# A change to a kernel

A Trainium2 kernel in raw Bass. Each change is traced through the code before it is run; then its result is given, and at the end why.

## The inputs

From the reference program:

~~~python
kernel_name = 'mk_gnn_preln_d4_gnn_r8_113cc4'
~~~

The reference program's inputs, by name, type and shape:

~~~text
x: float32 [12500, 64]
src: int32 [400000]
dst: int32 [400000]
edge_weight: float32 [400000]
L0_gnn_W1: float32 [128, 64]
L0_gnn_b1: float32 [64]
L0_gnn_W2: float32 [64, 64]
L0_gnn_b2: float32 [64]
L1_gnn_W: float32 [64, 64]
L1_gnn_b: float32 [64]
L2_gnn_W1: float32 [128, 64]
L2_gnn_b1: float32 [64]
L2_gnn_W2: float32 [128, 64]
L2_gnn_b2: float32 [64]
L3_gnn_W_self: float32 [64, 64]
L3_gnn_b_self: float32 [64]
L3_gnn_W_neigh: float32 [64, 64]
L3_gnn_b_neigh: float32 [64]
~~~

## The kernel

This version passes the check below. Parts that the changes do not touch are left out, as marked.

~~~python
import concourse.bass as bass
from concourse import mybir
from contextlib import ExitStack
N, E, D = 12500, 400000, 64
P = 128
TILES = -(-N // P)
ROWS = P * TILES
LANE = E // P
K = 25
R = 5
BLOCKS = LANE // K
# ... lines 12 to 18 stand in the diff
BEYOND = 2.0 * E
def build(nc, x, src, dst, edge_weight, l0_w1, l0_b1, l0_w2, l0_b2, l1_w, l1_b,
          l2_w1, l2_b1, l2_w2, l2_b2, l3_ws, l3_bs, l3_wn, l3_bn, out):
    f32, bf16, i32 = mybir.dt.float32, mybir.dt.bfloat16, mybir.dt.int32
    ALU, ACT, AX = mybir.AluOpType, mybir.ActivationFunctionType, mybir.AxisListType
    assert N <= ROWS and E == P * LANE and LANE == K * R * ITERS and BLOCKS == R * ITERS
    ctx = ExitStack()
    with ctx:
        def sb(name, shape, dt=f32):
            return ctx.enter_context(nc.sbuf_tensor(name, shape, dt))
# ... lines 29 to 31 left out
        def sem(name):
            if name not in sems:
                sems[name] = ctx.enter_context(nc.semaphore(name))
            return sems[name]
        def dram(name, shape, dt=f32):
            return nc.dram_tensor(name, shape, dt).ap()
        tab_edge_a = dram("tab_edge_a", (ROWS, D))
        tab_edge_b = dram("tab_edge_b", (ROWS, D))
# ... lines 40 to 42 left out
        tab_last = dram("tab_last", (ROWS, D))
        edge_rows = dram("edge_rows", (E, D))
        first_rows = dram("first_rows", (E, D))
        accs = [dram(f"acc{k}", (ROWS + P, D)) for k in range(ACC_SETS * ACC_PER_SET)]
        X = sb("X", [P, TILES, D])
        HM = sb("HM", [P, TILES, 2 * D])
        H, M = HM[:, :, 0:D], HM[:, :, D:2 * D]
        dst_f = sb("dst_f", [P, LANE])
        limit = dst_f
        keep = sb("keep", [P, LANE])
        ring = sb("ring", [P, R, K, D])
        fill = sb("fill", [P, R, K, D])
# ... lines 55 to 61 left out
        dup2 = sb("dup2", [P, K])
        dupjunk = sb("dupjunk", [P, 2, 4, P], bf16)
        hT = sb("hT", [P, 2, 512])
# ... lines 65 to 72 stand in the diff
        iota_i = sb("iota_i", [P, P], i32)
        iota_b = sb("iota_b", [P, P], bf16)
        colp_i = sb("colp_i", [P, 2], i32)
        lane0 = sb("lane0", [P, 1])
        spare = sb("spare", [P, 1])
        ones = sb("ones", [P, TILES])
        w_ab = sb("w_ab", [D, 2 * D])
        w_diag = sb("w_diag", [P, P])
# ... lines 81 to 86 stand in the diff
        stat = {n: sb("stat_" + n, [P, TILES]) for n in
                ("mean", "var", "rstd", "deg", "has", "incl", "nsrc", "ndst", "inv", "tmp")}
        eps = sb("eps", [P, 1])
        start_i = sb("start_i", [P, TILES], i32)
        end_i = sb("end_i", [P, TILES], i32)
        fix_i = sb("fix_i", [P, 1], i32)
        first_i = sb("first_i", [P, 1], i32)
        prev_i = sb("prev_i", [P, 1], i32)
        col = {n: sb("col_" + n, [P, 1]) for n in
               ("first", "prev", "cnt", "cont", "whole", "k", "contL", "offs", "tot")}
        krow = sb("krow", [D, P])
# ... lines 98 to 102 left out
        tp = [ps(f"tp{k}", [P, 512]) for k in range(2)]
        om = [ps(f"om{k}", [P, 512]) for k in range(2)]
        hist = ps("hist", [P, TILES])
# ... lines 106 to 109 left out
        nrows = lambda a: a.rearrange("(p t) f -> p t f", p=P)
# ... lines 111 to 113 left out
        def wait(e, name, n):
            if not (isinstance(n, int) and n <= 0):
                e.wait_ge(sem(name), n)
        def gate(e):
            e.sem_inc(sem("gate_" + e.engine.name), 1)
# ... lines 119 to 122 left out
        class Chain:
# ... lines 124 to 129 left out
            def clear(self):
                self.e.sem_clear(sem(self.name))
                self.n = 0
        def bcast(ap2, n=D):
# ... lines 134 to 189 stand in the diff
            chain(e.tensor_scalar(ti, val, 1.0 / TILES, None, ALU.mult))
            chain(e.tensor_copy(q, ti))
            chain(e.scalar_tensor_tensor(out=r, in0=q, scalar=-float(TILES), in1=val, op0=ALU.mult, op1=ALU.add))
            chain(e.tensor_scalar(t, r, 0.0, None, ALU.is_lt))
            chain(e.tensor_tensor(q, q, t, ALU.subtract))
            chain(e.scalar_tensor_tensor(out=r, in0=t, scalar=float(TILES), in1=r, op0=ALU.mult, op1=ALU.add))
            chain(e.tensor_scalar(t, r, float(TILES), None, ALU.is_ge))
            chain(e.tensor_tensor(q, q, t, ALU.add))
            chain(e.scalar_tensor_tensor(out=r, in0=t, scalar=-float(TILES), in1=r, op0=ALU.mult, op1=ALU.add))
        def onehots(e, name, base, groups):
            for g in range(groups):
                k = g % HBUF
                wait(e, name + "_used", base + g - HBUF + 1)
                for c in range(HG):
                    j = g * HG + c
                    e.tensor_scalar(oh_q[:, k, c, :], iota_b[:, :], hq[:, j:j + 1], None, ALU.is_equal)
                    last = e.tensor_scalar(oh_r[:, k, c, :], iota_b[:, 0:TILES], hr[:, j:j + 1], None, ALU.is_equal)
                last.then_inc(sem(name + "_made"), 1)
        def count_tensor(e, name, base, groups, first):
            for g in range(groups):
                k = g % HBUF
                wait(e, name + "_made", base + g + 1)
                for c in range(HG):
                    last = e.matmul(hist[:, :], oh_q[:, k, c, :], oh_r[:, k, c, :],
# ... lines 214 to 221 stand in the diff
            wait(e, f"indexed{r}", i * 16 + (l * 16 * ITERS + 16))
            gate(e)
            for j in range(K):
                e.indirect_dma_start(out=ring[:, r, j, :], out_offset=None, in_=table[:, :],
                                     in_offset=bass.IndirectOffsetOnAxis(ap=idx[:, r, j:j + 1], axis=0))\
                    .then_inc(sem(f"gathered{l}_{r}"), 16)
        def pass_index(e, l, i, r):
            wait(e, f"gathered{l}_{r}", i * (16 * K))
            if l == 0:
                gate(e)
                wait(e, "scanned", i * R + (r - R + 1))
            gate(e)
            e.dma_start(idx[:, r, :], src_l[:, bass.ds((i * R + r) * K, K)]).then_inc(sem(f"indexed{r}"), 16)
# ... lines 235 to 240 left out
        def scan_columns(e, chain, buf, r, mask, op0, op1, cols, other=None):
# ... lines 242 to 246 left out
        def sum_pass_vector(e, l):
            chain = Chain(e, "v_loop")
            def body(i):
                for r in range(R):
                    load_masks(e, chain, i, r)
                    wait(e, f"gathered{l}_{r}", i * (16 * K) + 16 * K)
                    scan_columns(e, chain, ring, r, mblk[:, 0, :], ALU.mult, ALU.add, range(K))
                    chain.clear()
                    e.sem_inc(sem("scanned"), 1)
            loop(e, body)
        def fix_tensor(e, l):
            e.wait_ge(sem("tailed"), l + 1)
            e.transpose(pa[0:D, 0:P], tail[:, :], ident[:, :]).then_inc(sem("tail_turned"), 1)
            e.wait_ge(sem("carried"), l + 1)
            e.transpose(pb[:, 0:D], carryT[:, 0:P], ident[0:D, 0:D]).then_inc(sem("carry_turned"), 1)
        def fix_vector(e, chain, l, op0, op1, row, colc):
            e.tensor_copy(tail[:, :], ring[:, R - 1, K - 1, :]).then_inc(sem("tailed"), 1)
            chain(e.memset(M, 0.0))
            e.sem_inc(sem("cleared"), 1)
            e.wait_ge(sem("tail_turned"), l + 1)
            e.tensor_tensor_scan(out=carryT[:, 1:P + 1], data0=row[:, :], data1=pa[0:D, 0:P], initial=0.0,
                                 op0=op0, op1=op1).then_inc(sem("carried"), 1)
            e.wait_ge(sem("carry_turned"), l + 1)
            e.wait_ge(sem("fix_read"), 16 * (l + 1))
            e.scalar_tensor_tensor(out=fixrow[:, :], in0=pb[:, 0:D], scalar=colc[:, 0:1], in1=fixrow[:, :],
                                   op0=op0, op1=op1).then_inc(sem("fix_made"), 1)
        def fix_gpsimd(e, l):
            for r in range(R):
                e.wait_ge(sem(f"stored{r}"), 16 * ITERS * (l + 1))
            e.indirect_dma_start(out=fixrow[:, :], out_offset=None, in_=edge_rows[:, :],
                                 in_offset=bass.IndirectOffsetOnAxis(ap=fix_i[:, 0:1], axis=0))\
                .then_inc(sem("fix_read"), 16)
            e.wait_ge(sem("fix_made"), l + 1)
            e.indirect_dma_start(out=edge_rows[:, :], out_offset=bass.IndirectOffsetOnAxis(ap=fix_i[:, 0:1], axis=0),
                                 in_=fixrow[:, :], in_offset=None).then_inc(sem("fix_written"), 16)
            e.wait_ge(sem("fix_written"), 16 * (l + 1))
            e.wait_ge(sem("cleared"), l + 1)
# ... lines 284 to 290 stand in the diff
                                     out_offset=bass.IndirectOffsetOnAxis(ap=start_i[:, t:t + 1], axis=0),
                                     in_=H[:, t, :], in_offset=None,
                                     bounds_check=E - 1, oob_is_err=False).then_inc(sem(f"placed{k}"), 16)
            e.indirect_dma_start(out=lane_init[:, :], out_offset=None, in_=table[:, :],
                                 in_offset=bass.IndirectOffsetOnAxis(ap=first_i[:, 0:1], axis=0))\
                .then_inc(sem(f"lane_read{k}"), 16)
        def lane_start_sync(e, k):
            e.wait_ge(sem(f"placed{k}"), 16 * TILES)
# ... lines 299 to 317 left out
        def wait_slot_added(e, i, r):
            if not (isinstance(i, int) and i == 0):
                for s in range(ACC_SETS):
# ... lines 321 to 332 stand in the diff
            e.dma_start(X[0:P - 1, :, :], x[0:(P - 1) * TILES, :].rearrange("(p t) f -> p t f", t=TILES))\
                .then_inc(sem("x_in"), 16)
            e.dma_start(X[P - 1:P, 0:LAST_ROWS, :], x[(P - 1) * TILES:N, :].rearrange("(p t) f -> p t f", p=1))\
                .then_inc(sem("x_in"), 16)
            for tile, w in ((w_ab[:, 0:D], l0_w1[0:D, :]), (w_ab[:, D:2 * D], l0_w1[D:2 * D, :]),
                            (w_gcn[:, :], l1_w[:, :]), (w_hop1[:, :], l2_w1[:, :]), (w_hop2[:, :], l2_w2[:, :]),
                            (w_lastT[:, 0:D], l3_ws[:, :]), (w_lastT[:, D:2 * D], l3_wn[:, :]),
                            *((bias[n][:, :], brow(b)) for n, b in (
                                ("e1", l0_b1), ("e2", l0_b2), ("gcn", l1_b), ("hop1", l2_b1), ("hop2", l2_b2),
                                ("last", l3_bs), ("last2", l3_bn)))):
# ... lines 343 to 345 left out
            e.dma_start(w_diag[D:P, D:P], l0_w2[:, :]).then_inc(sem("w_in"), 16)
            e.dma_start(keep[:, :].bitcast(i32), dst_l).then_inc(sem("dst_in"), 16)
# ... lines 348 to 362 stand in the diff
            lane_start_sync(e, 0)
            e.wait_ge(sem("acc_zeroed"), 16 * len(accs))
            for r in range(R):
                load_fill(e, 0, 0, r)
            with e.Fori(1, ITERS) as i:
                for r in range(R):
# ... lines 369 to 382 stand in the diff
                    wait(e, "messages", (i * R + (r - R + 1)) * NL)
                    gate(e)
                    load_fill(e, 4, i, r)
                    e.dma_start(idx[:, r, :], src_l[:, bass.ds((i * R + r) * K, K)]).then_inc(sem(f"first4_{r}"), 16)
                    e.dma_start(wblk[:, r, :], w_l[:, bass.ds((i * R + r) * K, K)]).then_inc(sem(f"first4_{r}"), 16)
# ... lines 388 to 396 stand in the diff
            e.dma_start(out[(P - 1) * TILES:N, :].rearrange("(p t) f -> p t f", p=1), X[P - 1:P, 0:LAST_ROWS, :])\
                .then_inc(sem("x_out"), 16)
            e.wait_ge(sem("x_out"), 32)
        @block.gpsimd
        def _(e):
# ... lines 402 to 405 left out
            chain(e.affine_select(out=ident[:, :], in_=ident[:, :], compare_op=ALU.not_equal, fill=1.0,
                                  base=0, pattern=[[-1, P]], channel_multiplier=1))
            chain(e.affine_select(out=before[:, :], in_=before[:, :], compare_op=ALU.is_gt, fill=0.0,
                                  base=0, pattern=[[1, P]], channel_multiplier=-1))
            chain(e.affine_select(out=earlier[:, :], in_=earlier[:, :], compare_op=ALU.is_gt, fill=0.0,
                                  base=0, pattern=[[-1, P]], channel_multiplier=1))
            chain(e.iota(iota_i[:, :], pattern=[[1, P]], base=0, channel_multiplier=0))
# ... lines 413 to 423 stand in the diff
            with e.Fori(1, ITERS) as i:
                for r in range(R):
# ... lines 426 to 438 stand in the diff
                for r in range(R):
                    wait(e, "messages", (i * R + r) * NL + NL)
                    wait(e, "targets", i * R + (r + 1))
                    gate(e)
                    for g in range(K // ACC_PER_SET):
# ... lines 444 to 449 left out
                        for a in range(ACC_PER_SET):
                            j = g * ACC_PER_SET + a
                            e.indirect_dma_start(
                                out=accs[s * ACC_PER_SET + a][:, :],
                                out_offset=bass.IndirectOffsetOnAxis(ap=idx2[:, r, j:j + 1], axis=0),
# ... lines 455 to 458 left out
        def _(e):
            chain = Chain(e, "v_chain")
            e.memset(X[96:P, :, :], 0.0).then_inc(sem("x_padded"), 1)
            e.memset(w_diag[:, :], 0.0).then_inc(sem("diag_clear"), 1)
            e.memset(fill[:, :, :, :], 0.0).then_inc(sem("fill_clear"), 1)
            chain(e.memset(ring[:, R - 1, K - 1, :], 0.0))
            e.wait_ge(sem("const"), 1)
            chain(e.tensor_copy(iota_b[:, :], iota_i[:, :]))
            chain(e.tensor_copy(lane0[:, :], colp_i[:, 0:1]))
            chain(e.tensor_copy(spare[:, :], colp_i[:, 1:2]))
# ... lines 469 to 485 stand in the diff
            chain(e.tensor_copy(col["first"][:, :], first_i[:, :]))
            chain(e.tensor_copy(col["prev"][:, :], prev_i[:, :]))
# ... lines 488 to 503 stand in the diff
            chain(e.tensor_scalar(limit[:, :], limit[:, :], FULL, None, ALU.mult))
            chain(e.scalar_tensor_tensor(out=fix_i[:, :], in0=col["cnt"][:, :], scalar=-1.0, in1=lane0[:, :],
                                         op0=ALU.add, op1=ALU.add))
            chain(e.tensor_tensor(col["cont"][:, :], col["first"][:, :], col["prev"][:, :], ALU.is_equal))
            chain(e.tensor_scalar(col["whole"][:, :], col["cnt"][:, :], float(LANE), None, ALU.is_equal))
# ... lines 509 to 517 stand in the diff
            e.wait_ge(sem("offset"), 1)
            chain(e.tensor_copy(col["offs"][:, :], pa[:, 0:1]))
# ... lines 520 to 530 stand in the diff
            e.sem_inc(sem("degrees"), 1)
            def body0(i):
                for r in range(R):
                    b = i * R + r
                    load_masks(e, loop_chain, i, r)
                    loop_chain(e.tensor_copy(mblk[:, 1, :], limit[:, bass.ds(b * K, K)]))
                    wait(e, f"first0_{r}", i * 16 + 16)
                    scan_columns(e, loop_chain, fill, r, mblk[:, 0, :], ALU.mult, ALU.add, range(K))
                    e.sem_inc(sem("filled0"), 1)
                    wait(e, f"gathered0_{r}", i * (16 * K) + 16 * K)
                    loop_chain(e.tensor_tensor(ring[:, r, :, :], ring[:, r, :, :], fill[:, r, :, :], ALU.add))
                    e.sem_inc(sem("summed0"), 1)
# ... lines 543 to 545 left out
                    for q, cols in enumerate(MAXQ):
                        wait(e, "products0", b * NQ + (q + 1))
                        scan_columns(e, loop_chain, ring, r, mblk[:, 1, :], ALU.min, ALU.max, cols, om[q % 2])
                        e.sem_inc(sem("taken0"), 1)
                    loop_chain.clear()
                    e.sem_inc(sem("scanned"), 1)
            loop(e, body0)
            fix_vector(e, chain, 0, ALU.min, ALU.max, krowL, col["contL"])
            e.wait_ge(sem("hs_used"), LANE // HG)
            chain(e.tensor_scalar(stat["nsrc"][:, :], hist[:, :], 1.0, None, ALU.max))
            e.sem_inc(sem("degrees"), 1)
# ... lines 557 to 613 stand in the diff
                    load_masks(e, loop_chain, i, r)
                    wait(e, f"first4_{r}", i * 48 + 48)
                    loop_chain(e.tensor_copy(srcf[:, :], idx[:, r, :]))
                    e.sem_inc(sem("numbered"), 1)
                    scan_columns(e, loop_chain, fill, r, mblk[:, 0, :], ALU.mult, ALU.add, range(K))
                    e.sem_inc(sem("filled4"), 1)
                    for q, cols in enumerate(LASTQ):
# ... lines 621 to 624 left out
                        for k, j in enumerate(cols):
# ... lines 626 to 628 left out
                            last = e.scalar_tensor_tensor(out=dupjunk[:, q % 2, k, :], in0=row, scalar=srcf[:, j:j + 1],
                                                          in1=earlier[:, :], op0=ALU.is_equal, op1=ALU.mult,
                                                          accum_out=dupc[:, j:j + 1])
                        last.then_inc(sem("matched"), 1)
                    wait(e, "matched", b * NL + NL)
                    loop_chain(e.tensor_scalar(dup1[:, :], dupc[:, :], 0.0, None, ALU.is_gt))
                    loop_chain(e.tensor_scalar(dup2[:, :], srcf[:, :], -1.0, spare[:, 0:1], ALU.mult, ALU.add))
                    loop_chain(e.tensor_tensor(dup2[:, :], dup2[:, :], dup1[:, :], ALU.mult))
                    wait_slot_added(e, i, r)
                    loop_chain(e.tensor_tensor(idx2[:, r, :], dup2[:, :], srcf[:, :], ALU.add))
# ... lines 639 to 656 stand in the diff
                for r in range(R):
                    b = i * R + r
                    wait(e, "summed0", b + 1)
                    e.activation(ring[:, r, :, :], ring[:, r, :, :], ACT.Relu).then_inc(sem("relued0"), 1)
                    for q, cols in enumerate(MAXQ):
# ... lines 662 to 664 left out
                        e.activation(hT[0:rows, q % 2, 0:w], tp[q % 2][0:rows, 0:w], ACT.Copy)\
                            .then_inc(sem("copied0"), 1)
                    pass_store(e, 0, i, r)
# ... lines 668 to 682 stand in the diff
                    wait_slot_added(e, i, r)
                    for q, cols in enumerate(LASTQ):
                        wait(e, "products4", b * NL + (q + 1))
                        e.activation(ring[:, r, cols[0]:cols[-1] + 1, :],
# ... lines 687 to 701 stand in the diff
                .then_inc(sem("offset"), 1)
            e.wait_ge(sem("placeable"), 1)
            def body0(i):
                for r in range(R):
                    b = i * R + r
                    wait(e, "relued0", b + 1)
                    for q, cols in enumerate(MAXQ):
                        wait(e, "copied0", b * NQ + (q - 1))
                        gate(e)
                        for k, c in enumerate(pairs(cols)):
                            m = len(c) * D
                            last = e.transpose(tp[q % 2][0:m, k * P:(k + 1) * P],
                                               ring[:, r, c[0]:c[-1] + 1, :], ident[:, :])
                        last.then_inc(sem("turned0"), 1)
                        wait(e, "copied0", b * NQ + (q + 1))
                        wait(e, "taken0", b * NQ + (q - 1))
                        for k, c in enumerate(pairs(cols)):
                            m = len(c) * D
                            last = e.matmul(om[q % 2][:, k * P:k * P + m], hT[0:m, q % 2, k * P:(k + 1) * P],
                                            w_diag[0:m, 0:m], start=True, stop=True)
                        last.then_inc(sem("products0"), 1)
                    count_tensor(e, "hs", b * (K // HG), K // HG, isinstance(i, int) and r == 0)
            loop(e, body0)
# ... lines 725 to 732 stand in the diff
                for k, j in enumerate(cols):
                    last = e.matmul(tp[q % 2][:, k * P:(k + 1) * P], srcf[:, j:j + 1].broadcast_to([P, P]),
                                    ident[:, :], start=True, stop=True)
                last.then_inc(sem("spread"), 1)
            def body4(i):
                for r in range(R):
# ... lines 739 to 741 left out
                    for q, cols in enumerate(LASTQ):
# ... lines 743 to 748 left out
                        for k, j in enumerate(cols):
                            last = e.matmul(om[q % 2][:, k * D:(k + 1) * D], eqw[:, q % 2, k, :],
                                            fill[:, r, j, :], start=True, stop=True)
# ... lines 752 to 759 stand in the diff
def kernel(**inputs):
    import numpy as _np
# ... lines 762 to 773 left out
~~~

## The check

Each version is built for the chip and then run in the instruction-level simulator with its race detector on. The run must end, and the outputs must be finite and agree with the reference within bounds. A version can fail by a data race, a semaphore race, a deadlock, NaN or inf, wrong values, a read of memory that it has not written, or a refusal by the build. The simulator fills memory that was never written with NaN and refuses most reads of bytes that still belong to an earlier tile.

## Change 1, to the kernel above

~~~diff
--- before.py
+++ after.py
@@ -12,7 +12,10 @@
 ITERS = BLOCKS // R
 HG = 5
 HBUF = 5
-HCOLS = 125
+CHUNK = 25
+PIVOTS = LANE // CHUNK
+NT = 7
+NGROUPS = TILES // NT
 ACC_SETS, ACC_PER_SET = 2, 5
 FULL = 3.4028234663852886e38
 LAST_ROWS = N - (P - 1) * TILES
@@ -65,8 +68,9 @@
         eqw = sb("eqw", [P, 2, 4, P])
         oh_q = sb("oh_q", [P, HBUF, HG, P], bf16)
         oh_r = sb("oh_r", [P, HBUF, HG, TILES], bf16)
-        hq, hr, ht = (sb(n, [P, HCOLS]) for n in ("hq", "hr", "ht"))
-        hi = sb("hi", [P, HCOLS], i32)
+        hq, hr, ht = (sb(n, [P, PIVOTS]) for n in ("hq", "hr", "ht"))
+        hi = sb("hi", [P, PIVOTS], i32)
+        pivot = sb("pivot", [P, PIVOTS])
         ident = sb("ident", [P, P])
         before = sb("before", [P, P])
         earlier = sb("earlier", [P, P])
@@ -81,6 +85,13 @@
         w_gcn = sb("w_gcn", [D, D])
         w_hop1 = sb("w_hop1", [P, D])
         w_hop2 = sb("w_hop2", [P, D])
+        node_f = sb("node_f", [P, TILES + 1])
+        node_i = sb("node_i", [P, TILES + 1], i32)
+        chunk_f = sb("chunk_f", [P, TILES + 1])
+        chunk_i = sb("chunk_i", [P, TILES + 1], i32)
+        edge0 = sb("edge0", [P, TILES + 1])
+        chunk_last = sb("chunk_last", [P, CHUNK], i32)
+        less_last = sb("less_last", [P, CHUNK])
         w_lastT = sb("w_lastT", [D, 2 * D])
         w_last = sb("w_last", [P, D])
         bias = {n: sb("bias_" + n, [P, D]) for n in ("e1", "e2", "gcn", "hop1", "hop2", "last", "last2")}
@@ -134,56 +145,52 @@
             return ap2.unsqueeze(2).broadcast_to([P, ap2.shape[1], n])
         def brow3(b, n):
             return b.unsqueeze(1).broadcast_to([P, n, D])
-        MM = {}
-        NGRP = -(-TILES // 4)
-        def mm_base(name):
-            return MM.setdefault(name, len(MM)) * NGRP
-        for n_ in ("ab", "gcn", "hop1", "hop2", "last"):
-            mm_base(n_)
-        def mm_tensor(e, name, c0, c1, rhs, m):
-            b = mm_base(name)
+        SUB = [range(a, min(a + 4, NT)) for a in range(0, NT, 4)]
+        assert len(SUB) % 2 == 0 and TILES == NT * NGROUPS
+        MM = {n: k * NGROUPS * len(SUB) for k, n in enumerate(("ab", "gcn", "hop1", "hop2", "last"))}
+        def batches(name, g):
+            return [(MM[name] + g * len(SUB) + q, q % 2, [g * NT + t for t in ts]) for q, ts in enumerate(SUB)]
+        def mm_tensor(e, name, g, c0, c1, rhs, m):
             kd = c1 - c0
-            for g in range(NGRP):
-                ts_ = range(4 * g, min(4 * g + 4, TILES))
-                wait(e, "mm_copied", b + g - 1)
-                for k, t in enumerate(ts_):
-                    last = e.transpose(tp[g % 2][0:kd, k * P:(k + 1) * P], HM[:, t, c0:c1], ident[:, :])
+            for n, u, ts in batches(name, g):
+                wait(e, "mm_copied", n - 1)
+                for k, t in enumerate(ts):
+                    last = e.transpose(tp[u][0:kd, k * P:(k + 1) * P], HM[:, t, c0:c1], ident[:, :])
                 last.then_inc(sem("mm_turned"), 1)
-                wait(e, "mm_copied", b + g + 1)
-                wait(e, "mm_taken", b + g - 1)
-                for k, t in enumerate(ts_):
-                    last = e.matmul(om[g % 2][:, k * m:(k + 1) * m], hT[0:kd, g % 2, k * P:(k + 1) * P],
+                wait(e, "mm_copied", n + 1)
+                wait(e, "mm_taken", n - 1)
+                for k, t in enumerate(ts):
+                    last = e.matmul(om[u][:, k * m:(k + 1) * m], hT[0:kd, u, k * P:(k + 1) * P],
                                     rhs, start=True, stop=True)
                 last.then_inc(sem("mm_done"), 1)
-        def mm_scalar(e, name, kd):
-            b = mm_base(name)
-            for g in range(NGRP):
-                n = min(4, TILES - 4 * g)
-                wait(e, "mm_turned", b + g + 1)
-                wait(e, "mm_done", b + g - 1)
-                e.activation(hT[0:kd, g % 2, 0:n * P], tp[g % 2][0:kd, 0:n * P], ACT.Copy)\
+        def mm_scalar(e, name, g, kd):
+            for n, u, ts in batches(name, g):
+                wait(e, "mm_turned", n + 1)
+                wait(e, "mm_done", n - 1)
+                e.activation(hT[0:kd, u, 0:len(ts) * P], tp[u][0:kd, 0:len(ts) * P], ACT.Copy)\
                     .then_inc(sem("mm_copied"), 1)
-        def mm_vector(e, chain, name, m, take):
-            b = mm_base(name)
-            for g in range(NGRP):
-                n = min(4, TILES - 4 * g)
-                wait(e, "mm_done", b + g + 1)
-                take(om[g % 2][:, 0:n * m].rearrange("p (n m) -> p n m", n=n), 4 * g, n)\
+        def mm_vector(e, name, g, m, take):
+            for n, u, ts in batches(name, g):
+                wait(e, "mm_done", n + 1)
+                take(om[u][:, 0:len(ts) * m].rearrange("p (n m) -> p n m", n=len(ts)), ts[0], len(ts))\
                     .then_inc(sem("mm_taken"), 1)
-            e.wait_ge(sem("mm_taken"), b + NGRP)
-        def norm_vector(e, chain, l):
-            chain(e.tensor_reduce(out=stat["mean"][:, :], in_=X[:, :, :], op=ALU.add, axis=AX.X))
-            chain(e.tensor_scalar(stat["mean"][:, :], stat["mean"][:, :], 1.0 / D, None, ALU.mult))
-            chain(e.tensor_tensor(H, X[:, :, :], bcast(stat["mean"][:, :]), ALU.subtract))
-            chain(e.tensor_tensor(M, H, H, ALU.mult))
-            e.tensor_reduce(out=stat["var"][:, :], in_=M, op=ALU.add, axis=AX.X).then_inc(sem("var"), 1)
-            e.wait_ge(sem("std"), l + 1)
-            chain(e.reciprocal(stat["rstd"][:, :], stat["tmp"][:, :]))
-            chain(e.scalar_tensor_tensor(out=H, in0=H, scalar=0.0, in1=bcast(stat["rstd"][:, :]),
-                                         op0=ALU.max, op1=ALU.mult))
-        def norm_scalar(e, l):
-            e.wait_ge(sem("var"), l + 1)
-            e.activation(stat["tmp"][:, :], stat["var"][:, :], ACT.Sqrt, bias=eps[:, 0:1], scale=1.0 / D)\
+            e.wait_ge(sem("mm_taken"), n + 1)
+        def norm_vector(e, chain, l, g):
+            ts = slice(g * NT, (g + 1) * NT)
+            xs, h, m = X[:, ts, :], H[:, ts, :], M[:, ts, :]
+            mean, var, rstd = (stat[n][:, ts] for n in ("mean", "var", "rstd"))
+            chain(e.tensor_reduce(out=mean, in_=xs, op=ALU.add, axis=AX.X))
+            chain(e.tensor_scalar(mean, mean, 1.0 / D, None, ALU.mult))
+            chain(e.tensor_tensor(h, xs, bcast(mean), ALU.subtract))
+            chain(e.tensor_tensor(m, h, h, ALU.mult))
+            e.tensor_reduce(out=var, in_=m, op=ALU.add, axis=AX.X).then_inc(sem("var"), 1)
+            e.wait_ge(sem("std"), l * NGROUPS + g + 1)
+            chain(e.reciprocal(rstd, rstd))
+            chain(e.scalar_tensor_tensor(out=h, in0=h, scalar=0.0, in1=bcast(rstd), op0=ALU.max, op1=ALU.mult))
+        def norm_scalar(e, l, g):
+            ts = slice(g * NT, (g + 1) * NT)
+            e.wait_ge(sem("var"), l * NGROUPS + g + 1)
+            e.activation(stat["rstd"][:, ts], stat["var"][:, ts], ACT.Sqrt, bias=eps[:, 0:1], scale=1.0 / D)\
                 .then_inc(sem("std"), 1)
         def divide(e, chain, val, n):
             q, r, t, ti = hq[:, 0:n], hr[:, 0:n], ht[:, 0:n], hi[:, 0:n]
@@ -214,8 +221,7 @@
                                     start=first and g == 0 and c == 0, stop=c == HG - 1,
                                     skip_group_check=True)
                 last.then_inc(sem(name + "_used"), 1)
-        HGRP = HCOLS // HG
-        HITERS = LANE // HCOLS
+        PGRP = PIVOTS // HG
         def gather_slot(e, l, i, r, table):
             wait(e, "scanned", i * R + (l * BLOCKS + r - R + 2))
             wait(e, f"stored{r}", i * 16 + l * 16 * ITERS)
@@ -284,7 +290,7 @@
             for t in range(TILES):
                 e.indirect_dma_start(out=M[:, t, :], out_offset=None, in_=edge_rows[:, :],
                                      in_offset=bass.IndirectOffsetOnAxis(ap=end_i[:, t:t + 1], axis=0),
-                                     bounds_check=E - 1, oob_is_err=False).then_inc(sem(f"node_rows{l}"), 16)
+                                     bounds_check=E - 1, oob_is_err=False).then_inc(sem(f"node_rows{t // NT}"), 16)
         def first_rows_gpsimd(e, k, table):
             for t in range(TILES):
                 e.indirect_dma_start(out=first_rows[:, :],
@@ -321,12 +327,15 @@
                     upto = len(range(s, (r + 1) * K // ACC_PER_SET, ACC_SETS))
                     wait(e, f"added{s}", i * (16 * ACC_PER_SET * SET_GROUPS[s])
                          - 16 * ACC_PER_SET * (SET_GROUPS[s] - upto))
-        def acc_buf(k):
-            if k == 0:
-                return M
-            t = ring if k % 2 else fill
-            return t[:, :, :, :].rearrange("p r k f -> p (r k) f")[:, 0:TILES, :]
+        def acc_buf(g, k):
+            t = (ring if g % 2 else fill)[:, :, :, :].rearrange("p r k f -> p (r k) f")
+            return t[:, k * NT:(k + 1) * NT, :]
         block = ctx.enter_context(nc.Block())
+        def store_table(e, l, table):
+            for g in range(NGROUPS):
+                ts = slice(g * NT, (g + 1) * NT)
+                e.wait_ge(sem("table_made"), (l - 1) * NGROUPS + g + 1)
+                e.dma_start(nrows(table)[:, ts, :], H[:, ts, :]).then_inc(sem(f"tab{l}"), 16)
         @block.sync
         def _(e):
             e.wait_ge(sem("x_padded"), 1)
@@ -348,15 +357,17 @@
             e.wait_ge(sem("const"), 1)
             e.dma_start(prev_i[1:P, :], dst_l[0:P - 1, LANE - 1:LANE], allow_slow_non_contiguous=True)\
                 .then_inc(sem("dst_in"), 16)
+            for r in range(R):
+                pass_index(e, 0, 0, r)
+            for g in range(NGROUPS):
+                ts = slice(g * NT, (g + 1) * NT)
+                e.wait_ge(sem("ab_made"), g + 1)
+                e.dma_start(nrows(tab_edge_b)[:, ts, :], M[:, ts, :]).then_inc(sem("tab0"), 16)
+            e.dma_start(nrows(tab_edge_a), H).then_inc(sem("tab_a"), 16)
             e.wait_ge(sem("fill_clear"), 1)
             zero = fill[:, :, :, :].rearrange("p r k f -> p (r k) f")
             for c in range(0, LANE, R * K):
                 e.dma_start(lrows(first_rows)[:, c:c + R * K, :], zero).then_inc(sem("zeroed"), 16)
-            e.wait_ge(sem("ab_made"), 1)
-            e.dma_start(nrows(tab_edge_b), M).then_inc(sem("tab0"), 16)
-            e.dma_start(nrows(tab_edge_a), H).then_inc(sem("tab0"), 16)
-            for r in range(R):
-                pass_index(e, 0, 0, r)
             for a in accs:
                 e.dma_start(a.rearrange("(p t) f -> p t f", p=P), zero[:, 0:TILES + 1, :])\
                     .then_inc(sem("acc_zeroed"), 16)
@@ -369,14 +380,12 @@
                     pass_index(e, 0, i, r)
                     load_fill(e, 0, i, r)
             for l, table in ((1, tab_gcn), (2, tab_hop1), (3, tab_hop2)):
-                e.wait_ge(sem("table_made"), l)
-                e.dma_start(nrows(table), H).then_inc(sem(f"tab{l}"), 16)
+                store_table(e, l, table)
                 def body(i):
                     for r in range(R):
                         pass_index(e, l, i, r)
                 loop(e, body)
-            e.wait_ge(sem("table_made"), 4)
-            e.dma_start(nrows(tab_last), H).then_inc(sem("tab4"), 16)
+            store_table(e, 4, tab_last)
             lane_start_sync(e, 1)
             def body4(i):
                 for r in range(R):
@@ -388,9 +397,11 @@
             loop(e, body4)
             for s in range(ACC_SETS):
                 e.wait_ge(sem(f"added{s}"), 16 * ACC_PER_SET * SET_GROUPS[s] * ITERS)
-            for k, a in enumerate(accs):
-                wait(e, "acc_summed", k - 2)
-                e.dma_start(acc_buf(k), nrows(a[0:ROWS, :])).then_inc(sem(f"acc_in{k}"), 16)
+            for g in range(NGROUPS):
+                ts = slice(g * NT, (g + 1) * NT)
+                wait(e, "aggregated", 3 * NGROUPS + g - 1)
+                for k, a in enumerate(accs):
+                    e.dma_start(acc_buf(g, k), nrows(a[0:ROWS, :])[:, ts, :]).then_inc(sem(f"acc_in{g % 2}"), 16)
             e.wait_ge(sem("x_final"), 1)
             e.dma_start(out[0:(P - 1) * TILES, :].rearrange("(p t) f -> p t f", t=TILES), X[0:P - 1, :, :])\
                 .then_inc(sem("x_out"), 16)
@@ -413,11 +424,19 @@
             chain(e.iota(colp_i[:, 0:1], pattern=[[0, 1]], base=0, channel_multiplier=LANE))
             chain(e.iota(colp_i[:, 1:2], pattern=[[0, 1]], base=ROWS, channel_multiplier=1))
             chain(e.memset(prev_i[:, :], -1))
+            chain(e.iota(node_i[:, :], pattern=[[1, TILES + 1]], base=0, channel_multiplier=TILES))
             e.sem_inc(sem("const"), 1)
-            e.wait_ge(sem("tab0"), 32)
+            e.wait_ge(sem("tab0"), 16 * NGROUPS)
             for r in range(R - 1):
                 gather_slot(e, 0, 0, r, tab_edge_b)
+            e.wait_ge(sem("chunked"), 1)
+            for t in range(TILES + 1):
+                e.indirect_dma_start(
+                    out=M[:, t, 0:CHUNK].bitcast(i32) if t < TILES else chunk_last[:, :], out_offset=None,
+                    in_=dst.rearrange("(c k) -> c k", k=CHUNK),
+                    in_offset=bass.IndirectOffsetOnAxis(ap=chunk_i[:, t:t + 1], axis=0)).then_inc(sem("chunks_in"), 16)
             e.wait_ge(sem("placeable"), 1)
+            e.wait_ge(sem("tab_a"), 16)
             e.wait_ge(sem("zeroed"), 16 * (LANE // (R * K)))
             first_rows_gpsimd(e, 0, tab_edge_a)
             gather_slot(e, 0, 0, R - 1, tab_edge_b)
@@ -426,13 +445,13 @@
                     gather_slot(e, 0, i, r, tab_edge_b)
             fix_gpsimd(e, 0)
             for l, table in ((1, tab_gcn), (2, tab_hop1), (3, tab_hop2)):
-                e.wait_ge(sem(f"tab{l}"), 16)
+                e.wait_ge(sem(f"tab{l}"), 16 * NGROUPS)
                 def body(i):
                     for r in range(R):
                         gather_slot(e, l, i, r, table)
                 loop(e, body)
                 fix_gpsimd(e, l)
-            e.wait_ge(sem("tab4"), 16)
+            e.wait_ge(sem("tab4"), 16 * NGROUPS)
             first_rows_gpsimd(e, 1, tab_last)
             e.wait_ge(sem("acc_zeroed"), 16 * len(accs))
             def body4(i):
@@ -469,17 +488,21 @@
             chain(e.memset(ones[:, :], 1.0))
             chain(e.memset(carryT[:, :], 0.0))
             chain(e.memset(eps[:, :], 1e-5))
-            e.wait_ge(sem("x_in"), 32)
-            norm_vector(e, chain, 0)
+            chain(e.tensor_copy(node_f[:, :], node_i[:, :]))
             e.wait_ge(sem("w_in"), 16 * 16)
             chain(e.tensor_tensor(w_ab[:, 0:D], w_ab[:, 0:D], w_ab[:, D:2 * D], ALU.subtract))
             chain(e.tensor_tensor(bias["last"][:, :], bias["last"][:, :], bias["last2"][:, :], ALU.add))
-            e.sem_inc(sem("normed"), 1)
             def take_ab(p, t, n):
                 e.tensor_tensor(H[:, t:t + n, :], p[:, :, 0:D], brow3(bias["e1"][:, :], n), ALU.add)
                 return e.tensor_copy(M[:, t:t + n, :], p[:, :, D:2 * D])
-            mm_vector(e, chain, "ab", 2 * D, take_ab)
-            e.sem_inc(sem("ab_made"), 1)
+            e.wait_ge(sem("x_in"), 32)
+            for g in range(NGROUPS + 1):
+                if g < NGROUPS:
+                    norm_vector(e, chain, 0, g)
+                    e.sem_inc(sem("normed"), 1)
+                if g:
+                    mm_vector(e, "ab", g - 1, 2 * D, take_ab)
+                    e.sem_inc(sem("ab_made"), 1)
             e.wait_ge(sem("dst_in"), 32)
             chain(e.tensor_copy(first_i[:, :], keep[:, 0:1].bitcast(i32)))
             chain(e.tensor_copy(dst_f[:, :], keep[:, :].bitcast(i32)))
@@ -488,16 +511,10 @@
             chain(e.tensor_tensor(keep[:, 1:LANE], dst_f[:, 1:LANE], dst_f[:, 0:LANE - 1], ALU.is_equal))
             chain(e.memset(keep[:, 0:1], 0.0))
             loop_chain = Chain(e, "v_loop")
-            def count(i):
-                divide(e, loop_chain, dst_f[:, bass.ds(i * HCOLS, HCOLS)], HCOLS)
-                onehots(e, "hd", i * HGRP, HGRP)
-                wait(e, "hd_made", i * HGRP + HGRP)
-                gate(e)
-                loop_chain.clear()
-            count(0)
-            with e.Fori(1, HITERS) as i:
-                count(i)
-            e.wait_ge(sem("hd_used"), LANE // HG)
+            chain(e.tensor_copy(pivot[:, :], dst_f[:, 0:LANE:CHUNK]))
+            divide(e, chain, pivot[:, :], PIVOTS)
+            onehots(e, "hd", 0, PGRP)
+            e.wait_ge(sem("hd_used"), PGRP)
             chain(e.tensor_scalar(oh_q[:, :, :, :].rearrange("p a b c -> p (a b c)")[:, 0:LANE], dst_f[:, :], col["first"][:, 0:1], 0.0, ALU.is_equal, ALU.add,
                                   accum_out=col["cnt"][:, :]))
             chain(e.tensor_scalar(limit[:, :], keep[:, :], 2.0, -1.0, ALU.mult, ALU.add))
@@ -509,9 +526,7 @@
             chain(e.tensor_tensor(col["k"][:, :], col["whole"][:, :], col["cont"][:, :], ALU.mult))
             chain(e.tensor_scalar(col["contL"][:, :], col["cont"][:, :], 2.0, -1.0, ALU.mult, ALU.add))
             chain(e.tensor_scalar(col["contL"][:, :], col["contL"][:, :], FULL, None, ALU.mult))
-            chain(e.tensor_copy(stat["deg"][:, :], hist[:, :]))
-            chain(e.tensor_scalar(stat["has"][:, :], stat["deg"][:, :], 0.0, None, ALU.is_gt))
-            chain(e.tensor_tensor_scan(out=stat["incl"][:, :], data0=ones[:, :], data1=stat["deg"][:, :],
+            chain(e.tensor_tensor_scan(out=stat["incl"][:, :], data0=ones[:, :], data1=hist[:, :],
                                        initial=0.0, op0=ALU.mult, op1=ALU.add))
             chain(e.tensor_copy(col["tot"][:, :], stat["incl"][:, TILES - 1:TILES]))
             e.sem_inc(sem("counted"), 1)
@@ -520,11 +535,25 @@
             chain(e.tensor_copy(krow[:, :], pb[0:D, :]))
             chain(e.tensor_scalar(krowL[:, :], krow[:, :], 2.0, -1.0, ALU.mult, ALU.add))
             chain(e.tensor_scalar(krowL[:, :], krowL[:, :], FULL, None, ALU.mult))
-            chain(e.tensor_scalar(stat["incl"][:, :], stat["incl"][:, :], col["offs"][:, 0:1], None, ALU.add))
+            chain(e.tensor_copy(chunk_f[:, 0:1], col["offs"][:, :]))
+            chain(e.tensor_scalar(chunk_f[:, 1:TILES + 1], stat["incl"][:, :], col["offs"][:, 0:1], None, ALU.add))
+            chain(e.tensor_scalar(chunk_f[:, :], chunk_f[:, :], -1.0, 0.0, ALU.add, ALU.max))
+            chain(e.tensor_copy(chunk_i[:, :], chunk_f[:, :]))
+            e.sem_inc(sem("chunked"), 1)
+            e.wait_ge(sem("chunks_in"), 16 * (TILES + 1))
+            mc = M[:, :, 0:CHUNK]
+            chain(e.tensor_tensor(mc, mc.bitcast(i32), bcast(node_f[:, 0:TILES], CHUNK), ALU.is_lt))
+            chain(e.tensor_reduce(out=edge0[:, 0:TILES], in_=mc, op=ALU.add, axis=AX.X))
+            chain(e.tensor_scalar(less_last[:, :], chunk_last[:, :], node_f[:, TILES:TILES + 1], None, ALU.is_lt))
+            chain(e.tensor_reduce(out=edge0[:, TILES:TILES + 1], in_=less_last[:, :], op=ALU.add, axis=AX.X))
+            chain(e.scalar_tensor_tensor(out=edge0[:, :], in0=chunk_f[:, :], scalar=float(CHUNK), in1=edge0[:, :],
+                                         op0=ALU.mult, op1=ALU.add))
+            chain(e.tensor_tensor(stat["deg"][:, :], edge0[:, 1:TILES + 1], edge0[:, 0:TILES], ALU.subtract))
+            chain(e.tensor_scalar(stat["has"][:, :], stat["deg"][:, :], 0.0, None, ALU.is_gt))
             chain(e.tensor_scalar(stat["tmp"][:, :], stat["has"][:, :], -BEYOND, BEYOND, ALU.mult, ALU.add))
-            chain(e.tensor_tensor(stat["incl"][:, :], stat["incl"][:, :], stat["tmp"][:, :], ALU.add))
-            chain(e.tensor_tensor(start_i[:, :], stat["incl"][:, :], stat["deg"][:, :], ALU.subtract))
-            chain(e.tensor_scalar(end_i[:, :], stat["incl"][:, :], -1.0, None, ALU.add))
+            chain(e.tensor_tensor(start_i[:, :], stat["tmp"][:, :], edge0[:, 0:TILES], ALU.add))
+            chain(e.scalar_tensor_tensor(out=end_i[:, :], in0=stat["tmp"][:, :], scalar=-1.0,
+                                         in1=edge0[:, 1:TILES + 1], op0=ALU.add, op1=ALU.add))
             e.sem_inc(sem("placeable"), 1)
             chain(e.tensor_scalar(stat["deg"][:, :], stat["deg"][:, :], 1.0, None, ALU.max))
             chain(e.reciprocal(stat["inv"][:, :], stat["deg"][:, :]))
@@ -557,57 +586,56 @@
             e.wait_ge(sem("rooted"), 2)
             chain(e.reciprocal(stat["nsrc"][:, :], stat["nsrc"][:, :]))
             chain(e.reciprocal(stat["ndst"][:, :], stat["ndst"][:, :]))
-            e.wait_ge(sem("node_rows0"), 16 * TILES)
-            chain(e.tensor_tensor(M, M, brow3(bias["e2"][:, :], TILES), ALU.add))
-            chain(e.tensor_tensor(H, M, M, ALU.subtract))
-            chain(e.scalar_tensor_tensor(out=H.bitcast(i32), in0=H, scalar=0.0, in1=bcast(stat["has"][:, :]),
-                                         op0=ALU.is_equal, op1=ALU.mult))
-            chain(e.tensor_tensor(M, M, X[:, :, :], ALU.add))
-            chain(e.copy_predicated(X[:, :, :], H.bitcast(i32), M))
-            norm_vector(e, chain, 1)
-            chain(e.tensor_tensor(H, H, bcast(stat["nsrc"][:, :]), ALU.mult))
-            e.sem_inc(sem("table_made"), 1)
+            for g in range(NGROUPS):
+                ts = slice(g * NT, (g + 1) * NT)
+                h, m, xs = H[:, ts, :], M[:, ts, :], X[:, ts, :]
+                e.wait_ge(sem(f"node_rows{g}"), 16 * NT)
+                chain(e.tensor_tensor(m, m, brow3(bias["e2"][:, :], NT), ALU.add))
+                chain(e.tensor_tensor(h, m, m, ALU.subtract))
+                chain(e.scalar_tensor_tensor(out=h.bitcast(i32), in0=h, scalar=0.0, in1=bcast(stat["has"][:, ts]),
+                                             op0=ALU.is_equal, op1=ALU.mult))
+                chain(e.tensor_tensor(m, m, xs, ALU.add))
+                chain(e.copy_predicated(xs, h.bitcast(i32), m))
+                norm_vector(e, chain, 1, g)
+                chain(e.tensor_tensor(h, h, bcast(stat["nsrc"][:, ts]), ALU.mult))
+                e.sem_inc(sem("table_made"), 1)
             sum_pass_vector(e, 1)
-            fix_vector(e, chain, 1, ALU.mult, ALU.add, krow, col["cont"])
-            e.wait_ge(sem("node_rows1"), 16 * TILES)
-            chain(e.tensor_tensor(M, M, bcast(stat["ndst"][:, :]), ALU.mult))
-            e.sem_inc(sem("aggregated"), 1)
             def take_gcn(p, t, n):
                 h, xs = H[:, t:t + n, :], X[:, t:t + n, :]
                 chain(e.tensor_tensor(h, p, brow3(bias["gcn"][:, :], n), ALU.add))
                 chain(e.scalar_tensor_tensor(out=h, in0=h, scalar=0.01, in1=h, op0=ALU.mult, op1=ALU.max))
                 return e.tensor_tensor(xs, xs, h, ALU.add)
-            mm_vector(e, chain, "gcn", D, take_gcn)
-            norm_vector(e, chain, 2)
-            e.sem_inc(sem("table_made"), 1)
-            sum_pass_vector(e, 2)
-            fix_vector(e, chain, 2, ALU.mult, ALU.add, krow, col["cont"])
-            e.wait_ge(sem("node_rows2"), 16 * TILES)
-            chain(e.tensor_tensor(M, M, bcast(stat["inv"][:, :]), ALU.mult))
-            e.sem_inc(sem("aggregated"), 1)
             def take_hop1(p, t, n):
                 h = H[:, t:t + n, :]
                 chain(e.tensor_tensor(h, p, brow3(bias["hop1"][:, :], n), ALU.add))
                 return e.tensor_scalar(h, h, 0.0, None, ALU.max)
-            mm_vector(e, chain, "hop1", D, take_hop1)
-            e.sem_inc(sem("table_made"), 1)
-            sum_pass_vector(e, 3)
-            fix_vector(e, chain, 3, ALU.mult, ALU.add, krow, col["cont"])
-            e.wait_ge(sem("node_rows3"), 16 * TILES)
-            chain(e.tensor_tensor(M, M, bcast(stat["inv"][:, :]), ALU.mult))
-            e.sem_inc(sem("aggregated"), 1)
             def take_add(name):
                 def take(p, t, n):
                     h, xs = H[:, t:t + n, :], X[:, t:t + n, :]
                     chain(e.tensor_tensor(h, p, brow3(bias[name][:, :], n), ALU.add))
                     return e.tensor_tensor(xs, xs, h, ALU.add)
                 return take
-            mm_vector(e, chain, "hop2", D, take_add("hop2"))
+            def nodes(l, name, factor, take, norm):
+                fix_vector(e, chain, l, ALU.mult, ALU.add, krow, col["cont"])
+                for g in range(NGROUPS + 1):
+                    if g < NGROUPS:
+                        ts = slice(g * NT, (g + 1) * NT)
+                        e.wait_ge(sem(f"node_rows{g}"), 16 * NT * (l + 1))
+                        chain(e.tensor_tensor(M[:, ts, :], M[:, ts, :], bcast(stat[factor][:, ts]), ALU.mult))
+                        e.sem_inc(sem("aggregated"), 1)
+                    if g:
+                        mm_vector(e, name, g - 1, D, take)
+                        if norm is not None:
+                            norm_vector(e, chain, norm, g - 1)
+                        e.sem_inc(sem("table_made"), 1)
+            nodes(1, "gcn", "ndst", take_gcn, 2)
+            sum_pass_vector(e, 2)
+            nodes(2, "hop1", "inv", take_hop1, None)
+            sum_pass_vector(e, 3)
+            nodes(3, "hop2", "inv", take_add("hop2"), 3)
             e.wait_ge(sem("w_turned"), 1)
             chain(e.tensor_copy(w_last[:, :], pa[:, 0:D]))
             e.sem_inc(sem("w_copied"), 1)
-            norm_vector(e, chain, 3)
-            e.sem_inc(sem("table_made"), 1)
             def body4(i):
                 for r in range(R):
                     b = i * R + r
@@ -639,18 +667,24 @@
                     loop_chain.clear()
                     e.sem_inc(sem("targets"), 1)
             loop(e, body4)
-            e.wait_ge(sem("acc_in0"), 16)
-            for k in range(1, len(accs)):
-                e.wait_ge(sem(f"acc_in{k}"), 16)
-                chain(e.tensor_tensor(M, M, acc_buf(k), ALU.add))
-                e.sem_inc(sem("acc_summed"), 1)
-            e.sem_inc(sem("aggregated"), 1)
-            mm_vector(e, chain, "last", D, take_add("last"))
+            for g in range(NGROUPS + 1):
+                if g < NGROUPS:
+                    m = M[:, g * NT:(g + 1) * NT, :]
+                    e.wait_ge(sem(f"acc_in{g % 2}"), 16 * len(accs) * (g // 2 + 1))
+                    chain(e.tensor_tensor(m, acc_buf(g, 0), acc_buf(g, 1), ALU.add))
+                    for k in range(2, len(accs)):
+                        chain(e.tensor_tensor(m, m, acc_buf(g, k), ALU.add))
+                    e.sem_inc(sem("aggregated"), 1)
+                if g:
+                    mm_vector(e, "last", g - 1, D, take_add("last"))
             e.sem_inc(sem("x_final"), 1)
         @block.scalar
         def _(e):
-            norm_scalar(e, 0)
-            mm_scalar(e, "ab", D)
+            for g in range(NGROUPS + 1):
+                if g < NGROUPS:
+                    norm_scalar(e, 0, g)
+                if g:
+                    mm_scalar(e, "ab", g - 1, D)
             e.wait_ge(sem("degrees"), 1)
             e.activation(stat["ndst"][:, :], stat["deg"][:, :], ACT.Sqrt).then_inc(sem("rooted"), 1)
             def body0(i):
@@ -668,15 +702,17 @@
             loop(e, body0)
             e.wait_ge(sem("degrees"), 2)
             e.activation(stat["nsrc"][:, :], stat["nsrc"][:, :], ACT.Sqrt).then_inc(sem("rooted"), 1)
-            for l, name, kd in ((1, "gcn", D), (2, "hop1", 2 * D), (3, "hop2", 2 * D)):
-                if l < 3:
-                    norm_scalar(e, l)
+            for g in range(NGROUPS):
+                norm_scalar(e, 1, g)
+            for l, name, kd, norm in ((1, "gcn", D, 2), (2, "hop1", 2 * D, None), (3, "hop2", 2 * D, 3)):
                 def body(i):
                     for r in range(R):
                         pass_store(e, l, i, r)
                 loop(e, body)
-                mm_scalar(e, name, kd)
-            norm_scalar(e, 3)
+                for g in range(NGROUPS):
+                    mm_scalar(e, name, g, kd)
+                    if norm is not None:
+                        norm_scalar(e, norm, g)
             def body4(i):
                 for r in range(R):
                     b = i * R + r
@@ -687,15 +723,15 @@
                                      om[q % 2][:, 0:len(cols) * D].rearrange("p (k f) -> p k f", f=D), ACT.Copy)\
                             .then_inc(sem("messages"), 1)
             loop(e, body4)
-            mm_scalar(e, "last", 2 * D)
+            for g in range(NGROUPS):
+                mm_scalar(e, "last", g, 2 * D)
         @block.tensor
         def _(e):
             e.wait_ge(sem("const"), 1)
-            e.wait_ge(sem("normed"), 1)
-            mm_tensor(e, "ab", 0, D, w_ab[:, :], 2 * D)
-            count_tensor(e, "hd", 0, HGRP, True)
-            with e.Fori(1, HITERS) as i:
-                count_tensor(e, "hd", i * HGRP, HGRP, False)
+            for g in range(NGROUPS):
+                e.wait_ge(sem("normed"), g + 1)
+                mm_tensor(e, "ab", g, 0, D, w_ab[:, :], 2 * D)
+            count_tensor(e, "hd", 0, PGRP, True)
             e.wait_ge(sem("counted"), 1)
             e.matmul(pa[:, 0:1], before[:, :], col["tot"][:, :], start=True, stop=True)
             e.matmul(pb[0:D, :], col["k"][:, 0:1].broadcast_to([P, D]), ident[:, :], start=True, stop=True)\
@@ -725,8 +761,9 @@
             fix_tensor(e, 0)
             for l, name, c0, rhs in ((1, "gcn", D, w_gcn), (2, "hop1", 0, w_hop1), (3, "hop2", 0, w_hop2)):
                 fix_tensor(e, l)
-                e.wait_ge(sem("aggregated"), l)
-                mm_tensor(e, name, c0, 2 * D, rhs[:, :], D)
+                for g in range(NGROUPS):
+                    e.wait_ge(sem("aggregated"), (l - 1) * NGROUPS + g + 1)
+                    mm_tensor(e, name, g, c0, 2 * D, rhs[:, :], D)
             e.transpose(pa[:, 0:D], w_lastT[:, :], ident[0:D, 0:D]).then_inc(sem("w_turned"), 1)
             def spread(b, q, cols):
                 wait(e, "matched", b * NL + (q + 1 - back(q)))
@@ -752,8 +789,9 @@
                         last.then_inc(sem("products4"), 1)
             loop(e, body4)
             e.wait_ge(sem("w_copied"), 1)
-            e.wait_ge(sem("aggregated"), 4)
-            mm_tensor(e, "last", 0, 2 * D, w_last[:, :], D)
+            for g in range(NGROUPS):
+                e.wait_ge(sem("aggregated"), 3 * NGROUPS + g + 1)
+                mm_tensor(e, "last", g, 0, 2 * D, w_last[:, :], D)
 _INS = ["x", "src", "dst", "edge_weight", "L0_gnn_W1", "L0_gnn_b1", "L0_gnn_W2", "L0_gnn_b2", "L1_gnn_W",
         "L1_gnn_b", "L2_gnn_W1", "L2_gnn_b1", "L2_gnn_W2", "L2_gnn_b2", "L3_gnn_W_self", "L3_gnn_b_self",
         "L3_gnn_W_neigh", "L3_gnn_b_neigh"]
~~~

### Trace

1. Hunks in order.
 - Constants: `HCOLS` becomes `CHUNK = 25`, `PIVOTS = 125`, `NT = 7`, `NGROUPS = 14`.
 - SBUF: `hq/hr/ht/hi` keep 125 columns; `pivot`, `node_f/i`, `chunk_f/i`, `edge0`, `chunk_last`, `less_last` are new.
 - `batches` and the `mm_*` and `norm_*` helpers work per group, on banks `tp/om[u]` and sems `mm_*`, `var`, `std`.
 - `PGRP`; `node_rows{t // NT}`; `acc_buf(g, k)`; `store_table`.
 - Sync: the prologue is reordered and `tab_a` is new; tables are stored by group; accumulators are read by group.
 - GpSimd: `node_i` iota, 99 chunk gathers, larger `tab` waits.
 - Vector: grouped ab stage, pivot histogram, `edge0` arithmetic, `nodes`, grouped final sum.
 - Scalar and tensor: matching loops.

2. Space. The printed tiles total: X 25088, HM 50176, dst_f and keep 25000, ring and fill 64000, dup2/dupjunk/hT 6244, eqw 4096, oh_q/oh_r 11300, hq..hi 2000, pivot 500. Then ident/before/earlier 1536, iota through ones 1176, w_ab/w_diag 1024, three weights 768, new node/chunk tiles 2180, w_last pair 768, bias 1792, stat 3920, eps through col 836, krow 512: 202916 bytes. Left-out tiles whose uses show (idx, idx2, wblk, mblk, carryT, krowL, tail, fixrow, lane_init, srcf, dup) come to about 3.8 KB, near 206.7 KB against the Trainium skill's usable space of about 208 KiB. It fits, though the exact left-out shapes do not show.

3. Batch numbers. `SUB` is ranges 0..3 and 4..6, two per group, so `n` has the parity of `u`. ab takes 0..27, gcn 28..55, hop1 56..83, hop2 84..111, last 112..139. For n=30 (gcn, g=1, u=0), the tensor engine waits `mm_copied` 29, so batch 28 has left tp[0]; then `mm_copied` 31 and `mm_taken` 29, so om[0] is free. Scalar waits `mm_done` 29 before rewriting hT[:,0]. Widths: 4*128 = 512 fp32, one bank. At n=139 the same holds. No bank is accessed by two engines together.

4. Can the interleaved ab loops lock? Vector at g=0 increments `var` to 1 and waits `std` 1; scalar supplies it. At g=1, vector waits `std` 2; scalar runs norm 1 before `mm_scalar` 0, so it arrives. Vector then takes group 0, which needs only `normed` 1. At g=14 only the take remains on both. The `w_in` wait moved ahead of `x_in`, but sync issues both before any wait on ab; `const` and `diag_clear` come earlier still. It moves.

5. The `nodes` loops. Vector at g raises `aggregated`, then does mm and norm for g-1. Scalar does `mm_scalar` g, then `norm_scalar` g. For nodes(1), g=1: `aggregated` is 2, tensor finishes group 0, scalar copies it, vector takes it and raises `var` to 29 = 2*14+1, exactly what `norm_scalar(2,0)` awaits. Last: 42. hop2 uses l=3, giving 43..56; norm 1 gave 15..28. `aggregated` ends nodes at 42, and the final stage waits 43..56. `table_made` reaches 14, 28, 42, 56, matching `(l - 1) * NGROUPS + g + 1`.

6. `norm_scalar` now writes `stat["rstd"]` and vector inverts it in place after `std`. The earlier reader of that slice ran under `chain` before the next `var`. Ordered.

7. Do shared semaphores count ambiguously? `node_rows{g}` gets 7*16 = 112 per layer and the wait is 112*(l+1). Layer l+1 gathers follow `cleared` l+2, which vector raises after all 14 waits of layer l. `acc_in0` is shared by groups 0 and 2: sync waits `aggregated` 43 before group 2, and vector raises 43 only after its 160 wait. For g=13 the wait on `acc_in1` is 160*7. The `tab{l}` waits demand the full 224.

8. `acc_buf`: k=9 ends at row 70 of 125. Group 0 fills `fill`, group 1 `ring`; the `added` waits come first, and each scatter follows the message copy and its matmul. Group 2 overwrites `fill` only after group 0's sums are chained. No overlap.

9. Pivots. `pivot` copies `dst_f[:, 0:LANE:CHUNK]`, 125 values, before `limit` (the same tile) is rewritten. `onehots` issues 25 groups, with slot waits `hd_used` g-4; the tensor count runs 25, starting hist at g=0. The removed loop waited `hd_made` before reusing hq; `hd_used` 25 now implies every one. `oh_q` junk (3200 columns ≥ 3125) follows that wait.

10. Values. Take n = p*98+t. `chunk_f[:,0]` is the count of pivots below the partition's first node; column t+1 counts pivots ≤ node t. Minus one, clamped at 0, gives the last chunk whose pivot is below n. Then edge0 = 25*c + count below n inside it. With no pivot below n, chunk 0 contributes 0. For n=12544, c=15999 and the count is 25: 400000. An equal run spanning chunks is still counted by strict `is_lt`. `deg`, `start_i`, `end_i` equal the old formulas; empty nodes get 800000 and skip. The values are exact in fp32, which the Trainium skill grants below 2^24. This rests on dst being sorted, which the adjacent-equality `keep` masks and run ends also use.

11. Does the chunk gather race on M? It writes `M[:, t, 0:CHUNK]` after `tab0` 224 (all M stores landed) and `chunked`; indices lie in 0..15999 of 16000 rows. Vector waits 16*99 before reading, and reads only those 25 columns plus `chunk_last`, all written. hist is read by the scan before `counted`; the next hist writer starts after `placeable`. The scan has one PSUM input. The int32/fp32 compare fits the engine's fp32 conversion.

12. H. `tab_a` is waited for on gpsimd before `first_rows_gpsimd`, which reads H alongside the store. Vector rewrites H after pass 0, whose gather slot 4 follows the wait and whose fill follows `placed0`. Table stores read group g while vector writes other groups. The next gathers wait for all 14, and vector's later writes follow those gathers.

13. Prologue. `pass_index(e,0,0,r)` moved up: its `gathered` and `scanned` counts are ≤ 0, so no wait. gpsimd takes four slots, then waits `chunked`; vector reaches that without needing anything gpsimd does after `const`, and gets `placeable` from the gathers. `zeroed` and `acc_zeroed` still precede `load_fill`. No cycle.

14. No fault was found. The riskiest access is the gather into M over bytes sync had been storing, closed by `e.wait_ge(sem("tab0"), 16 * NGROUPS)`. The forecast is a pass; residual doubt sits with space and builder rules on the new operands.

Verdict before the run: it passes the check (chance of passing: 84 in 100).

### Result

The version passed the check.

## Why change 1 passed

A near version failed with a data race:

~~~text
RaceCondition: Single-core race (core 0)
WRITE(oh_q) without proper synchronization with prior op READ(oh_q) which is PE instruction #297, but this WRITE is only synchronized with PE instructions through #296.
Prior Instruction I-17094 :  PE Matmult wait:S[hd_made]>=21 out=[dt.float32@hist_set:[[98, 128], [1, 98]]] in=[dt.bfloat16@oh_r_set:[[2450, 128], [1, 98]], dt.bfloat16@oh_q_set:[[3200, 128], [1, 128]]] start_tensor_calc=False stop_tensor_calc=False tile_size=(128, 128) tile_position=(0, 0) 
[cut]
~~~

From that version to this one:

~~~diff
--- before.py
+++ after.py
@@ -291,5 +291,5 @@
                 e.indirect_dma_start(out=M[:, t, :], out_offset=None, in_=edge_rows[:, :],
                                      in_offset=bass.IndirectOffsetOnAxis(ap=end_i[:, t:t + 1], axis=0),
-                                     bounds_check=E - 1, oob_is_err=False).then_inc(sem(f"node_rows{l}"), 16)
+                                     bounds_check=E - 1, oob_is_err=False).then_inc(sem(f"node_rows{t // NT}"), 16)
         def first_rows_gpsimd(e, k, table):
             for t in range(TILES):
@@ -515,4 +515,5 @@
             divide(e, chain, pivot[:, :], PIVOTS)
             onehots(e, "hd", 0, PGRP)
+            e.wait_ge(sem("hd_used"), PGRP)
             chain(e.tensor_scalar(oh_q[:, :, :, :].rearrange("p a b c -> p (a b c)")[:, 0:LANE], dst_f[:, :], col["first"][:, 0:1], 0.0, ALU.is_equal, ALU.add,
                                   accum_out=col["cnt"][:, :]))
@@ -589,5 +590,5 @@
                 ts = slice(g * NT, (g + 1) * NT)
                 h, m, xs = H[:, ts, :], M[:, ts, :], X[:, ts, :]
-                e.wait_ge(sem("node_rows0"), 16 * NT * (g + 1) if g + 1 < NGROUPS else 16 * TILES)
+                e.wait_ge(sem(f"node_rows{g}"), 16 * NT)
                 chain(e.tensor_tensor(m, m, brow3(bias["e2"][:, :], NT), ALU.add))
                 chain(e.tensor_tensor(h, m, m, ALU.subtract))
@@ -620,5 +621,5 @@
                     if g < NGROUPS:
                         ts = slice(g * NT, (g + 1) * NT)
-                        e.wait_ge(sem(f"node_rows{l}"), 16 * NT * (g + 1))
+                        e.wait_ge(sem(f"node_rows{g}"), 16 * NT * (l + 1))
                         chain(e.tensor_tensor(M[:, ts, :], M[:, ts, :], bcast(stat[factor][:, ts]), ALU.mult))
                         e.sem_inc(sem("aggregated"), 1)
~~~

The tightest place is the reuse of `oh_q` as junk output. After `onehots(e, "hd", 0, PGRP)`, Vector writes `oh_q` flattened over `0:LANE`: 3125 of 3200 columns, that is slots 0 to 3 (640 columns each) and 565 columns of slot 4. Tensor still reads those slots. `onehots` itself only waits for `base + g - HBUF + 1`; for the last group, g=24, that is `hd_used` 20, the end of group 19. Groups 20 to 24 stay unordered.

`e.wait_ge(sem("hd_used"), PGRP)` asks for 25, and each group's last matmul raises `hd_used` by one, so all five are finished.

The near version lacks that line. It also differs in three `node_rows` lines, which the message does not concern. Its message names a WRITE of `oh_q` against PE #297, whose `hd_made>=21` is `base + g + 1` at g=20, first use of slot 0 after group 19. Being "only synchronized with PE instructions through #296" fits a wait of 20 (#296 is likely group 19's last matmul).

The deciding rule comes from code and message: Vector must wait for the last reader. The skill's overview agrees that engines synchronise only through semaphores. The earlier kernel had `e.wait_ge(sem("hd_used"), LANE // HG)`. A chip run of the near version is not run.

The trace in hindsight. The forecast was right. Step 9 decided it: slot waits of g-4, 25 groups, 3200 columns against 3125, and junk written after `hd_used` 25; all recount correctly. The byte total in step 2 and the counts in steps 3, 5, 7 and 8 also recount.

Step 4, "needs only `normed` 1", is false: the take waits `mm_done`, whose matmuls also wait scalar's `mm_copied`; scalar supplies it after norm 1, so the conclusion stands.

Step 10, "empty nodes get 800000", is false: `start_i` is 800000 plus `edge0`, still out of bounds and skipped.

Step 12, "reads H alongside the store", is false: gpsimd waits `tab_a` 16 before `first_rows_gpsimd`, so the store has landed by then. Both only read H, so the conclusion stands.

Step 2's 3.8 KB rests on left-out shapes, and step 4's `diag_clear` order on left-out lines. The pass settles the build's space and operand doubts.

To carry over. When a loop with slot reuse is shortened and its buffer is then reused as scratch, check for a wait on the last group's consumer count. The slot wait inside the loop leaves the final `HBUF` groups unordered.
